# A change to a kernel

A Trainium2 kernel in Tile. Each change is traced through the code before it is run; then its result is given, and at the end why.

## The kernel

This version passes the check below.

~~~python
import math
from contextlib import ExitStack
import concourse.bass as bass
import concourse.tile as tile
from concourse import mybir
from concourse.masks import make_identity
from concourse._compat import with_exitstack
F32 = mybir.dt.float32
BF16 = mybir.dt.bfloat16
I32 = mybir.dt.int32
U16 = mybir.dt.uint16
AF = mybir.ActivationFunctionType
ALU = mybir.AluOpType
AX = mybir.AxisListType
PSUM = bass.MemoryType.PSUM
EPS = 1e-5
HEADS = 8
FAR = 2.0**120
LIMIT = 1e20
@with_exitstack
def kernel_body(ctx: ExitStack, tc: tile.TileContext, t: dict, out: bass.AP):
    nc = tc.nc
    x, adj = t["x"], t["adj"]
    B, N, D = x.shape
    P = 128
    NQ = N // P
    ND = D // P
    HD = D // HEADS
    HPC = P // HD
    DFF = t["L0_gnn_W1"].shape[1]
    NF = DFF // P
    SCALE = 1.0 / math.sqrt(HD)
    const = ctx.enter_context(tc.tile_pool(name="const", bufs=1))
    ctx.enter_context(nc.allow_non_contiguous_dma(reason="biases, once"))
    ident = const.tile([P, P], F32, name="ident")
    make_identity(nc, ident)
    ident_b = const.tile([P, P], BF16, name="ident_b")
    nc.vector.tensor_copy(ident_b, ident)
    neg_half = const.tile([P, NQ], F32, name="neg_half")
    nc.gpsimd.memset(neg_half, -0.5)
    ones = const.tile([P, HD], F32, name="ones")
    nc.gpsimd.memset(ones, 1.0)
    total = const.tile([P, N // HD], F32, name="total")
    nc.gpsimd.memset(total, 0.0)
    resident = []
    def weight(name):
        w = t[name]
        k, m = w.shape
        w_t = const.tile([P, k // P, m], F32, name=f"w_{name}")
        resident.append((w_t, w.rearrange("(c p) m -> p c m", p=P)))
        return w_t
    def spread(name, start=0, size=D):
        v = t[name]
        v_t = const.tile([P, size], F32, name=f"s_{name}")
        src = bass.AP(tensor=v.tensor, offset=v.offset + start, ap=[[0, P], [1, size]])
        resident.append((v_t, src))
        return v_t
    def column(name, start=0, size=D):
        v_t = const.tile([P, size // P], F32, name=f"c_{name}_{start}")
        resident.append((v_t, t[name][start : start + size].rearrange("(c p) -> p c", p=P)))
        return v_t
    wqkv = weight("L0_gnn_Wqkv")
    proj = [
        (
            [wqkv[:, :, i * D : (i + 1) * D] for i in range(3)],
            column("L0_gnn_bqkv", 0),
            column("L0_gnn_bqkv", D),
            column("L0_gnn_bqkv", 2 * D),
        )
    ]
    wo = [weight("L0_gnn_Wo")]
    bo = [spread("L0_gnn_bo")]
    w1, b1 = weight("L0_gnn_W1"), column("L0_gnn_b1", 0, DFF)
    w2, b2 = weight("L0_gnn_W2"), spread("L0_gnn_b2")
    g1, be1 = spread("L0_gnn_ln1_g"), spread("L0_gnn_ln1_b")
    g2, be2 = spread("L0_gnn_ln2_g"), spread("L0_gnn_ln2_b")
    proj.append(
        (
            [weight(f"L1_gnn_W{c}") for c in "qkv"],
            column("L1_gnn_bq"),
            column("L1_gnn_bk"),
            column("L1_gnn_bv"),
        )
    )
    wo.append(weight("L1_gnn_Wo"))
    bo.append(spread("L1_gnn_bo"))
    bov = [const.tile([P, D], F32, name=f"bov_{layer}") for layer in range(2)]
    def statistics(small, y, n):
        c = y.shape[1]
        mv = small.tile([P, c, 2], F32, tag="mv", name=f"mv_{n}")
        rs = small.tile([P, c], F32, tag="rs", name=f"rs_{n}")
        for i in range(c):
            st = small.tile([P, 6], F32, tag="st", name=f"st_{n}_{i}")
            nc.vector.bn_stats(st, y[:, i, :])
            nc.vector.bn_aggr(mv[:, i, :], st)
        nc.gpsimd.tensor_scalar(rs, mv[:, :, 1], EPS, None, ALU.add)
        nc.gpsimd.tensor_tensor(rs, rs, neg_half[:, :c], ALU.pow)
        return mv, rs
    def norm(small, dst, y, n):
        mv, rs = statistics(small, y, n)
        for i in range(y.shape[1]):
            nc.vector.tensor_scalar(
                dst[:, i, :], y[:, i, :], mv[:, i, 0:1], rs[:, i : i + 1], ALU.subtract, ALU.mult
            )
    def norm_affine(small, dst, y, g, b, n):
        mv, rs = statistics(small, y, n)
        for i in range(y.shape[1]):
            c = small.tile([P, D], F32, tag="cent", name=f"cent_{n}_{i}", bufs=2)
            nc.vector.scalar_tensor_tensor(c, y[:, i, :], mv[:, i, 0:1], g, ALU.subtract, ALU.mult)
            nc.vector.scalar_tensor_tensor(dst[:, i, :], c, rs[:, i : i + 1], b, ALU.mult, ALU.add)
    def plain(pools: ExitStack):
        work = pools.enter_context(tc.tile_pool(name="work", bufs=2))
        small = pools.enter_context(tc.tile_pool(name="small", bufs=4))
        ps_s = pools.enter_context(tc.tile_pool(name="ps_s", bufs=1, space=PSUM))
        ps_a = pools.enter_context(tc.tile_pool(name="ps_a", bufs=1, space=PSUM))
        ps_d = pools.enter_context(tc.tile_pool(name="ps_d", bufs=3, space=PSUM))
        hbm = pools.enter_context(tc.tile_pool(name="hbm", bufs=2, space=bass.MemoryType.DRAM))
        BEATS = ND * NQ
        def value_bias(layer):
            ps = ps_d.tile([P, D], F32, tag="d", name=f"psB_{layer}")
            bv = proj[layer][3]
            for k in range(ND):
                nc.tensor.matmul(
                    ps, bv[:, k : k + 1].to_broadcast([P, P]), wo[layer][:, k, :], start=(k == 0), stop=(k == ND - 1)
                )
            nc.vector.tensor_tensor(bov[layer], ps, bo[layer], ALU.add)
        def add_row(dst, row):
            nc.gpsimd.dma_start(out=dst, in_=row[:, None, :].to_broadcast([P, NQ, D]), accum_op=ALU.add)
        class Absent:
            def __getattr__(self, name):
                return lambda *args, **kw: None
        class Graph:
            def __init__(self, b):
                self.b = b
                self.mv, self.rs, self.pf, self.total = {}, {}, {}, {}
            def tile(self, tag, shape, dtype=F32, **kw):
                t = work.tile([P, *shape], dtype, tag=tag, name=f"{tag}_{self.b}", **kw)
                setattr(self, tag, t)
                return t
            def load(self):
                if not hasattr(self, "x"):
                    nc.sync.dma_start(out=self.tile("x", [NQ, D]), in_=x[self.b].rearrange("(c p) d -> p c d", p=P))
            def again(self):
                if not hasattr(self, "x1"):
                    nc.sync.dma_start(out=self.tile("x1", [NQ, D]), in_=x[self.b].rearrange("(c p) d -> p c d", p=P))
            def cast(self):
                if hasattr(self, "code"):
                    return
                self.code = hbm.tile([N, N], BF16, tag="code", name=f"code_{self.b}")
                nc.gpsimd.dma_start(
                    out=self.code.rearrange("(p c) k -> p (c k)", p=P),
                    in_=adj[self.b].rearrange("(p c) k -> p (c k)", p=P),
                )
            def entries(self):
                if hasattr(self, "m0"):
                    return
                nc.sync.dma_start(
                    out=self.tile("m0", [NQ, N], BF16), in_=self.code.rearrange("(c p) k -> p c k", p=P)
                )
                self.tile("m1", [NQ, N], BF16, bufs=3)
                for i in range(NQ):
                    nc.sync.dma_start_transpose(out=self.m1[:, i, :], in_=self.code[:, i * P : (i + 1) * P])
            def masks(self):
                nc.vector.tensor_tensor(self.m0, self.m0, self.m1, ALU.max)
                diagonal = self.m0.rearrange("p c (k q) -> p (c k) q", q=P)[:, :: NQ + 1, :]
                nc.vector.tensor_tensor(diagonal, diagonal, ident_b[:, None, :].to_broadcast([P, NQ, P]), ALU.max)
                nc.vector.tensor_scalar(self.m0, self.m0, 0.0, None, ALU.is_gt)
                nc.vector.tensor_scalar(self.m1, self.m1, 0.0, None, ALU.not_equal)
            def constants(self, a, b):
                for dst, src in resident[a:b]:
                    nc.sync.dma_start(out=dst, in_=src)
            def once(self):
                if self.b == 0:
                    value_bias(0)
            def once1(self):
                if self.b == 0:
                    value_bias(1)
            def residual(self):
                add_row(self.x1, bov[0])
                add_row(self.x, be2)
            def flip(self, n, i):
                if i == 0:
                    self.tile("v", [NQ, D])
                    self.tile("kT", [ND, N])
                if n > 0:
                    h, j = divmod(i, 2)
                    dst, src = self.flipped(n, h)[:, :, j * P : (j + 1) * P], getattr(self, f"x{n}")[:, i, :]
                    nc.sync.dma_start_transpose(out=dst, in_=src.bitcast(U16))
                elif self.b > 0:
                    src = x[self.b, i * 2 * P : (i + 1) * 2 * P, :]
                    nc.sync.dma_start_transpose(out=self.flipped(0, i), in_=src.bitcast(U16))
            def flipped(self, n, h):
                t = self.x2[:, :2, :] if n == 1 else self.v[:, 2 * h : 2 * h + 2, :]
                return t.rearrange("p c d -> p (c d)").bitcast(U16).rearrange("p (a q) -> p a q", q=2 * P)
            def sorted(self, n, h):
                t = self.x2[:, 2:, :].rearrange("p c d -> p (c d)") if n == 1 else self.kT[:, h, :]
                return t.bitcast(U16).rearrange("p (a q) -> p a q", q=2 * P)
            def sort(self, n, h):
                if n == 0 and self.b == 0:
                    return
                src, dst = self.flipped(n, h), self.sorted(n, h)
                for w in range(2):
                    for i in range(2):
                        nc.sync.dma_start(
                            out=dst[i * P // 2 : (i + 1) * P // 2, w * ND : (w + 1) * ND, :], in_=src[w::2, i::2, :]
                        )
            def join(self, n, h):
                if n == 0 and self.b == 0:
                    self.transpose(self.x, h)
                    return
                if h == 0:
                    self.tile("xT", [ND, N])
                words = self.xT.bitcast(U16).rearrange("p c (q w) -> p c q w", w=2)
                for w in range(2):
                    nc.scalar.copy(
                        words[:, :, h * 2 * P : (h + 1) * 2 * P, w], self.sorted(n, h)[:, w * ND : (w + 1) * ND, :]
                    )
            def transpose(self, src, h):
                if h == 0:
                    self.tile("xT", [ND, N])
                ps = ps_d.tile([P, ND, 2 * P], F32, tag="d", name=f"psT_{self.b}_{h}")
                for c in range(ND):
                    for j in range(2):
                        nc.tensor.transpose(
                            ps[:, c, j * P : (j + 1) * P], src[:, 2 * h + j, c * P : (c + 1) * P], ident
                        )
                nc.scalar.copy(self.xT[:, :, h * 2 * P : (h + 1) * 2 * P], ps)
            def value(self, layer, h):
                if h == 0 and layer != 0:
                    self.tile("v", [NQ, D])
                ps = ps_d.tile([P, 2, D], F32, tag="d", name=f"psV_{self.b}_{h}")
                for j in range(2):
                    at = slice((2 * h + j) * P, (2 * h + j + 1) * P)
                    for i in range(ND):
                        nc.tensor.matmul(
                            ps[:, j, :],
                            self.xT[:, i, at],
                            proj[layer][0][2][:, i, :],
                            start=(i == 0),
                            stop=(i == ND - 1),
                        )
                nc.scalar.copy(self.v[:, 2 * h : 2 * h + 2, :], ps)
            def query_key(self, layer, which, c, h=None):
                tag = ("qT", "kT")[which]
                dst = getattr(self, tag) if c or h or (which and layer == 0) else self.tile(tag, [ND, N])
                w, bias = proj[layer][0][which], proj[layer][1 + which]
                at = slice(0, N) if h is None else slice(h * 2 * P, (h + 1) * 2 * P)
                ps = ps_d.tile([P, at.stop - at.start], F32, tag="d", name=f"psQK_{self.b}_{which}_{c}_{h}")
                for i in range(ND):
                    nc.tensor.matmul(
                        ps, w[:, i, c * P : (c + 1) * P], self.xT[:, i, at], start=(i == 0), stop=(i == ND - 1)
                    )
                nc.scalar.activation(dst[:, c, at], ps, AF.Identity, bias=bias[:, c : c + 1])
            def scores(self, layer, k):
                if k == 0:
                    self.layer, self.p, self.acc = layer, {}, {}
                hg, kc = divmod(k, NQ)
                s = ps_s.tile([P, HPC, N], F32, tag="s", name=f"psS_{self.b}_{k}")
                for j in range(HPC):
                    at = slice(j * HD, (j + 1) * HD)
                    for half in range(2):
                        key = kc * P + half * P // 2
                        nc.tensor.matmul(
                            s[half * P // 2 : (half + 1) * P // 2, j, :],
                            self.kT[at, hg, key : key + P // 2],
                            self.qT[at, hg, :],
                            start=True,
                            stop=True,
                        )
                p = work.tile([P, HPC, N], F32, tag="p", name=f"p_{self.b}_{k}", bufs=8)
                nc.scalar.activation(p, s, AF.Exp, scale=SCALE)
                self.p[k] = p
            def masked(self, layer, k):
                p, m = self.p[k], (self.m0, self.m1)[layer]
                nc.vector.tensor_tensor(p, p, m[:, k % NQ, None, :].to_broadcast([P, HPC, N]), ALU.mult)
            def product(self, k):
                hg, kc = divmod(k, NQ)
                if kc == 0:
                    self.acc[hg] = ps_a.tile([P, N], F32, tag="acc", name=f"psA_{self.b}_{hg}")
                for j in range(HPC):
                    h = hg * HPC + j
                    nc.tensor.matmul(
                        self.acc[hg][j * HD : (j + 1) * HD, :],
                        self.v[:, kc, h * HD : (h + 1) * HD],
                        self.p[k][:, j, :],
                        start=(kc == 0),
                        stop=(kc == NQ - 1),
                    )
                if kc == NQ - 1:
                    if hg == 0:
                        self.tile("cT", [ND, N], bufs=1)
                    nc.scalar.copy(self.cT[:, hg, :], self.acc[hg])
            def pair(self, k):
                if not self.final():
                    nc.gpsimd.dma_start(out=self.p[k], in_=self.p[k + 1], accum_op=ALU.add)
            def fold(self, dst, a, b):
                if not self.final():
                    nc.vector.tensor_tensor(self.p[dst], self.p[a], self.p[b], ALU.add)
            def add(self, dst, a):
                if not self.final():
                    nc.gpsimd.dma_start(out=self.p[dst], in_=self.p[a], accum_op=ALU.add)
            def final(self):
                return self.b == B - 1 and self.layer == 1
            def sums(self, k, hg, first=False, last=False):
                if first:
                    self.total[hg] = ps_d.tile([P, N], F32, tag="d", name=f"psR_{self.b}_{hg}")
                beats = [k]
                if self.final():
                    beats = range(hg * NQ, (hg + 1) * NQ) if last else []
                    first = True
                for i in beats:
                    for j in range(HPC):
                        nc.tensor.matmul(
                            self.total[hg][j * HD : (j + 1) * HD, :],
                            ones,
                            self.p[i][:, j, :],
                            start=first and i == beats[0],
                            stop=last and i == beats[-1],
                        )
            def divide(self, hg):
                sT = small.tile([P, N // HD, HD], F32, tag="sT", name=f"sT_{self.b}_{hg}", bufs=1)
                nc.vector.transpose(sT.rearrange("p a b -> p (a b)"), self.total[hg])
                r = small.tile([P, N // HD], F32, tag="r", name=f"r_{self.b}_{hg}")
                nc.vector.reciprocal(r, sT[:, :, 0])
                nc.gpsimd.tensor_tensor(total, total, sT[:, :, 0], ALU.add)
                nc.gpsimd.tensor_tensor(total, total, r, ALU.add)
                rT = small.tile([P, N], F32, tag="sT", name=f"rT_{self.b}_{hg}", bufs=1)
                nc.vector.transpose(rT, r[:, :, None].to_broadcast([P, N // HD, HD]))
                nc.vector.tensor_tensor(self.cT[:, hg, :], self.cT[:, hg, :], rT, ALU.mult)
            def statistics(self, y, n, i):
                if i == 0:
                    self.mv[n] = small.tile([P, NQ, 2], F32, tag=f"mv{n}", name=f"mv_{self.b}_{n}", bufs=2)
                    self.rs[n] = small.tile([P, NQ, 1], F32, tag=f"rs{n}", name=f"rs_{self.b}_{n}", bufs=2)
                st = small.tile([P, 6], F32, tag="st", name=f"st_{self.b}_{n}_{i}")
                nc.vector.bn_stats(st, y)
                nc.vector.bn_aggr(self.mv[n][:, i, :], st)
            def root(self, n, a, b):
                rs = self.rs[n][:, a:b, :]
                nc.gpsimd.tensor_scalar(rs, self.mv[n][:, a:b, 1:2], EPS, None, ALU.add)
                nc.gpsimd.tensor_tensor(rs, rs, neg_half[:, a:b, None], ALU.pow)
            def mean(self, n, i):
                return self.mv[n][:, i, 0:1]
            def affine(self, dst, y, g, b, n, i):
                c = small.tile([P, D], F32, tag="cent", name=f"cent_{self.b}_{n}_{i}", bufs=1)
                nc.vector.scalar_tensor_tensor(c, y, self.mean(n, i), g, ALU.subtract, ALU.mult)
                nc.vector.scalar_tensor_tensor(dst, c, self.rs[n][:, i, :], b, ALU.mult, ALU.add)
            def residual_statistics(self, psum, r, n, i):
                y = small.tile([P, D], F32, tag="y", name=f"y_{self.b}_{n}_{i}", bufs=4)
                nc.vector.tensor_tensor(y, psum, r[:, i, :], ALU.add)
                self.y[i] = y
                self.statistics(y, n, i)
            def project(self, layer, h):
                if h == 0:
                    self.y, self.po = {}, {}
                ps = ps_d.tile([P, 2, D], F32, tag="d", name=f"psO_{self.b}_{layer}_{h}")
                for j in range(2):
                    at = slice((2 * h + j) * P, (2 * h + j + 1) * P)
                    for k in range(ND):
                        nc.tensor.matmul(
                            ps[:, j, :], self.cT[:, k, at], wo[layer][:, k, :], start=(k == 0), stop=(k == ND - 1)
                        )
                self.po[h] = ps
            def out0(self, i):
                self.residual_statistics(self.po[i // 2][:, i % 2, :], self.x1, 1, i)
            def norm1(self, i):
                self.affine(self.x1[:, i, :], self.y.pop(i), g1, be1, 1, i)
            def hidden(self, h, f):
                if f == 0:
                    self.hT = getattr(self, "hT", {})
                    self.hT[h] = work.tile([P, NF, 2 * P], F32, tag="hT", name=f"hT_{self.b}_{h}", bufs=1)
                ps = ps_d.tile([P, 2, 2 * P], F32, tag="d", name=f"psH_{self.b}_{h}_{f}")
                for j in range(2):
                    at = slice((f + j) * P, (f + j + 1) * P)
                    for c in range(ND):
                        nc.tensor.matmul(
                            ps[:, j, :],
                            w1[:, c, at],
                            self.xT[:, c, h * 2 * P : (h + 1) * 2 * P],
                            start=(c == 0),
                            stop=(c == ND - 1),
                        )
                for j in range(2):
                    nc.scalar.activation(self.hT[h][:, f + j, :], ps[:, j, :], AF.Relu, bias=b1[:, f + j : f + j + 1])
            def residual1(self):
                add_row(self.x1, b2)
                self.tile("x2", [NQ, D])
            def residual2(self):
                add_row(self.x2, bov[1])
            def mlp(self, i):
                h, j = divmod(i, 2)
                ps = ps_d.tile([P, D], F32, tag="d", name=f"psF_{self.b}_{i}")
                for f in range(NF):
                    nc.tensor.matmul(
                        ps, self.hT[h][:, f, j * P : (j + 1) * P], w2[:, f, :], start=(f == 0), stop=(f == NF - 1)
                    )
                self.pf[i] = ps
            def out2(self, i):
                self.residual_statistics(self.pf[i], self.x1, 2, i)
            def norm2(self, i):
                z = small.tile([P, D], F32, tag="z", name=f"z_{self.b}_{i}", bufs=2)
                self.affine(z, self.y.pop(i), g2, self.x[:, i, :], 2, i)
                self.y[i] = z
                self.statistics(z, 3, i)
            def norm3(self, i):
                mean, rs = self.mean(3, i), self.rs[3][:, i, :]
                nc.vector.tensor_scalar(self.x2[:, i, :], self.y.pop(i), mean, rs, ALU.subtract, ALU.mult)
            def out1(self, i):
                self.residual_statistics(self.po[i // 2][:, i % 2, :], self.x2, 4, i)
            def offset(self, a, b):
                if a == 0:
                    self.ms = small.tile([P, NQ, 1], F32, tag="ms", name=f"ms_{self.b}", bufs=2)
                nc.vector.scalar_tensor_tensor(
                    self.ms[:, a:b, :], self.mv[4][:, a:b, 0:1], -1.0, self.rs[4][:, a:b, :], ALU.mult, ALU.mult
                )
            def norm4(self, i):
                nc.scalar.activation(
                    self.x2[:, i, :], self.y.pop(i), AF.Identity, bias=self.ms[:, i, :], scale=self.rs[4][:, i, :]
                )
            def store(self):
                nc.sync.dma_start(out=out[self.b].rearrange("(c p) d -> p c d", p=P), in_=self.x2)
        graphs = [Absent()] * 3 + [Graph(b) for b in range(B)] + [Absent()] * 4
        def period(a, b, c, d, e):
            c.scores(0, 0)
            a.fold(3, 6, 7)
            b.hidden(1, 0)
            b.hidden(1, 2)
            c.scores(0, 1)
            c.masked(0, 0)
            b.hidden(1, 4)
            b.hidden(1, 6)
            c.masked(0, 1)
            a.fold(3, 3, 4)
            c.once()
            c.scores(0, 2)
            c.masked(0, 2)
            b.mlp(3)
            b.out2(3)
            a.sums(3, 1, first=True, last=True)
            a.product(7)
            c.scores(0, 3)
            c.product(0)
            b.mlp(2)
            c.residual()
            a.divide(1)
            b.root(2, 3, 4)
            a.project(1, 0)
            c.scores(0, 4)
            b.transpose(b.x2, 0)
            b.norm2(3)
            c.masked(0, 3)
            c.pair(0)
            b.out2(2)
            b.root(3, 3, 4)
            b.root(2, 2, 3)
            b.norm3(3)
            a.out1(0)
            a.project(1, 1)
            b.norm2(2)
            c.scores(0, 5)
            c.product(1)
            b.root(3, 2, 3)
            c.product(2)
            c.product(3)
            a.out1(1)
            c.masked(0, 4)
            b.norm3(2)
            c.scores(0, 7)
            c.masked(0, 5)
            b.transpose(b.x2, 1)
            b.query_key(1, 1, 0, 0)
            c.product(4)
            a.out1(3)
            a.out1(2)
            c.pair(2)
            a.root(4, 0, 2)
            c.pair(4)
            c.scores(0, 6)
            c.masked(0, 7)
            a.offset(0, 2)
            b.query_key(1, 0, 0, 0)
            c.masked(0, 6)
            c.fold(2, 2, 0)
            b.query_key(1, 1, 0, 1)
            a.norm4(0)
            a.norm4(1)
            b.query_key(1, 0, 0, 1)
            b.query_key(1, 1, 1)
            b.scores(1, 0)
            c.fold(3, 6, 7)
            c.product(5)
            c.product(6)
            a.root(4, 2, 4)
            a.offset(2, 4)
            c.product(7)
            c.sums(2, 0, first=True, last=True)
            b.scores(1, 2)
            b.query_key(1, 0, 1)
            d.entries()
            c.fold(3, 3, 4)
            c.divide(0)
            d.load()
            d.flip(0, 0)
            d.sort(0, 0)
            d.again()
            d.flip(0, 1)
            c.sums(3, 1, first=True, last=True)
            b.masked(1, 2)
            b.scores(1, 1)
            c.divide(1)
            e.cast()
            b.residual2()
            b.value(1, 0)
            b.masked(1, 0)
            a.norm4(3)
            a.norm4(2)
            b.value(1, 1)
            c.once1()
            b.masked(1, 1)
            b.scores(1, 5)
            c.project(0, 0)
            c.project(0, 1)
            b.scores(1, 3)
            c.out0(0)
            c.out0(1)
            c.root(1, 0, 2)
            c.norm1(0)
            c.norm1(1)
            b.product(0)
            b.product(1)
            b.product(2)
            d.join(0, 0)
            c.out0(3)
            c.out0(2)
            b.scores(1, 7)
            d.sort(0, 1)
            c.transpose(c.x1, 0)
            a.store()
            d.value(0, 0)
            b.scores(1, 6)
            c.hidden(0, 0)
            b.pair(0)
            b.masked(1, 3)
            c.root(1, 2, 4)
            b.pair(2)
            c.hidden(0, 2)
            d.masks()
            c.norm1(2)
            c.norm1(3)
            b.masked(1, 5)
            d.join(0, 1)
            c.hidden(0, 4)
            c.hidden(0, 6)
            b.masked(1, 7)
            b.masked(1, 6)
            b.scores(1, 4)
            c.transpose(c.x1, 1)
            d.query_key(0, 1, 0)
            d.value(0, 1)
            d.query_key(0, 0, 0)
            d.query_key(0, 0, 1)
            c.mlp(0)
            d.query_key(0, 1, 1)
            c.residual1()
            c.mlp(1)
            b.product(3)
            b.fold(2, 2, 0)
            b.masked(1, 4)
            c.out2(0)
            c.out2(1)
            b.sums(2, 0, first=True, last=True)
            c.root(2, 0, 2)
            b.product(4)
            b.product(5)
            c.norm2(0)
            c.norm2(1)
            b.product(6)
            c.root(3, 0, 2)
            b.pair(4)
            c.norm3(1)
            c.norm3(0)
            b.divide(0)
        def opening(a, b, c, d):
            a.load()
            a.constants(0, 4)
            a.flip(0, 0)
            a.constants(4, 6)
            a.constants(17, 20)
            a.join(0, 0)
            a.constants(10, 12)
            a.join(0, 1)
            a.query_key(0, 0, 0)
            a.query_key(0, 1, 0)
            a.value(0, 0)
            a.scores(0, 0)
            b.flip(0, 0)
            a.cast()
            a.entries()
            a.query_key(0, 1, 1)
            b.sort(0, 0)
            a.scores(0, 1)
            a.constants(20, 22)
            a.masks()
            a.again()
            b.flip(0, 1)
            b.sort(0, 1)
            a.flip(0, 1)
            a.value(0, 1)
            a.masked(0, 0)
            a.masked(0, 1)
            a.scores(0, 3)
            a.query_key(0, 0, 1)
            a.scores(0, 2)
            a.masked(0, 2)
            a.masked(0, 3)
            a.once()
            a.product(0)
            b.join(0, 0)
            a.scores(0, 4)
            a.product(1)
            a.product(2)
            a.scores(0, 5)
            a.masked(0, 4)
            a.once1()
            a.masked(0, 5)
            a.product(3)
            a.scores(0, 6)
            a.pair(0)
            a.constants(12, 14)
            b.value(0, 0)
            b.join(0, 1)
            a.product(4)
            a.scores(0, 7)
            a.pair(2)
            a.masked(0, 6)
            a.product(5)
            a.masked(0, 7)
            b.value(0, 1)
            a.sort(0, 1)
            a.pair(4)
            b.query_key(0, 1, 0)
            b.query_key(0, 0, 0)
            b.cast()
            a.fold(2, 2, 0)
            a.fold(3, 6, 7)
            b.scores(0, 0)
            a.fold(3, 3, 4)
            a.sums(2, 0, first=True, last=True)
            a.product(6)
            b.scores(0, 1)
            a.residual()
            a.product(7)
            a.sums(3, 1, first=True, last=True)
            a.divide(0)
            a.divide(1)
            b.scores(0, 2)
            b.query_key(0, 1, 1)
            a.project(0, 0)
            a.out0(0)
            a.out0(1)
            b.scores(0, 3)
            b.query_key(0, 0, 1)
            a.project(0, 1)
            b.entries()
            a.root(1, 0, 2)
            a.constants(6, 8)
            a.constants(14, 17)
            a.constants(8, 10)
            a.norm1(0)
            a.norm1(1)
            a.out0(3)
            a.out0(2)
            b.once()
            c.flip(0, 0)
            b.load()
            a.root(1, 2, 4)
            b.again()
            a.transpose(a.x1, 0)
            b.masks()
            b.masked(0, 0)
            a.norm1(3)
            a.norm1(2)
            b.masked(0, 2)
            b.scores(0, 4)
            b.masked(0, 1)
            b.masked(0, 3)
            a.hidden(0, 0)
            a.hidden(0, 2)
            a.hidden(0, 4)
            a.hidden(0, 6)
            b.scores(0, 7)
            b.once1()
            a.transpose(a.x1, 1)
            a.mlp(0)
            a.mlp(1)
            a.residual1()
            b.scores(0, 5)
            b.product(0)
            b.product(1)
            b.product(2)
            b.product(3)
            a.hidden(1, 0)
            b.residual()
            b.masked(0, 4)
            a.out2(0)
            a.out2(1)
            a.root(2, 0, 2)
            a.hidden(1, 6)
            a.hidden(1, 2)
            a.hidden(1, 4)
            b.scores(0, 6)
            a.norm2(0)
            a.norm2(1)
            b.masked(0, 5)
            a.root(3, 0, 2)
            a.norm3(0)
            a.norm3(1)
            b.masked(0, 7)
            b.pair(0)
            c.cast()
            b.pair(2)
            a.transpose(a.x2, 0)
            a.mlp(3)
            a.out2(3)
            b.masked(0, 6)
            a.root(2, 3, 4)
            a.mlp(2)
            a.out2(2)
            a.norm2(3)
            a.root(2, 2, 3)
            b.product(4)
            b.product(5)
            b.product(6)
            b.product(7)
            a.value(1, 0)
            a.norm2(2)
            a.root(3, 3, 4)
            a.root(3, 2, 3)
            b.pair(4)
            a.query_key(1, 1, 0, 0)
            a.norm3(2)
            a.norm3(3)
            a.sort(0, 0)
            c.sort(0, 0)
            c.flip(0, 1)
            c.sort(0, 1)
            c.entries()
            c.load()
            c.again()
            a.transpose(a.x2, 1)
            b.fold(3, 6, 7)
            b.fold(2, 2, 0)
            c.join(0, 0)
            a.query_key(1, 0, 0, 0)
            a.query_key(1, 0, 0, 1)
            a.query_key(1, 1, 0, 1)
            c.value(0, 0)
            a.scores(1, 0)
            a.query_key(1, 0, 1)
            a.query_key(1, 1, 1)
            a.scores(1, 1)
            b.fold(3, 3, 4)
            c.join(0, 1)
            a.masked(1, 0)
            b.sums(2, 0, first=True, last=True)
            b.sums(3, 1, first=True, last=True)
            b.divide(0)
            b.divide(1)
            a.product(0)
            a.scores(1, 2)
            c.value(0, 1)
            c.query_key(0, 0, 0)
            a.scores(1, 3)
            a.value(1, 1)
            a.masked(1, 1)
            a.masked(1, 2)
            a.masked(1, 3)
            b.project(0, 0)
            c.query_key(0, 0, 1)
            b.project(0, 1)
            b.out0(0)
            b.out0(1)
            a.scores(1, 4)
            a.product(1)
            d.cast()
            a.pair(0)
            a.residual2()
            b.root(1, 0, 2)
            a.product(2)
            a.product(3)
            b.norm1(1)
            b.norm1(0)
            a.scores(1, 6)
            b.out0(3)
            b.out0(2)
            b.transpose(b.x1, 0)
            c.query_key(0, 1, 0)
            c.masks()
            a.scores(1, 5)
            b.root(1, 2, 4)
            a.pair(2)
            b.hidden(0, 0)
            b.norm1(2)
            a.masked(1, 6)
            b.norm1(3)
            a.masked(1, 5)
            a.fold(2, 2, 0)
            a.masked(1, 4)
            b.hidden(0, 6)
            b.hidden(0, 4)
            b.hidden(0, 2)
            c.query_key(0, 1, 1)
            a.scores(1, 7)
            b.transpose(b.x1, 1)
            b.mlp(0)
            b.mlp(1)
            b.residual1()
            a.masked(1, 7)
            b.out2(0)
            a.product(4)
            a.sums(2, 0, first=True, last=True)
            b.out2(1)
            b.root(2, 0, 2)
            a.product(5)
            a.product(6)
            b.norm2(0)
            b.norm2(1)
            b.root(3, 0, 2)
            a.divide(0)
            a.pair(4)
            b.norm3(1)
            b.norm3(0)
        def closing(a, b, c):
            c.scores(0, 0)
            b.hidden(1, 0)
            b.hidden(1, 4)
            c.scores(0, 2)
            a.product(7)
            b.hidden(1, 2)
            c.scores(0, 1)
            b.hidden(1, 6)
            b.transpose(b.x2, 0)
            c.scores(0, 3)
            a.fold(3, 6, 7)
            c.masked(0, 0)
            a.fold(3, 3, 4)
            a.sums(3, 1, first=True, last=True)
            c.product(0)
            c.masked(0, 1)
            c.masked(0, 2)
            c.product(1)
            c.scores(0, 4)
            b.mlp(3)
            c.scores(0, 5)
            c.once1()
            c.masked(0, 3)
            c.pair(0)
            a.divide(1)
            c.masked(0, 4)
            b.out2(3)
            b.mlp(2)
            c.masked(0, 5)
            b.out2(2)
            b.root(2, 3, 4)
            a.project(1, 0)
            c.scores(0, 6)
            c.product(2)
            b.root(2, 2, 3)
            c.pair(2)
            a.project(1, 1)
            a.out1(0)
            b.norm2(3)
            b.norm2(2)
            c.product(3)
            c.scores(0, 7)
            b.root(3, 3, 4)
            b.root(3, 2, 3)
            c.product(4)
            a.out1(3)
            b.norm3(3)
            b.norm3(2)
            a.out1(1)
            a.out1(2)
            a.root(4, 0, 2)
            b.transpose(b.x2, 1)
            b.query_key(1, 0, 0, 0)
            b.query_key(1, 1, 0, 0)
            c.pair(4)
            b.query_key(1, 0, 0, 1)
            c.masked(0, 7)
            c.fold(2, 2, 0)
            c.masked(0, 6)
            a.offset(0, 2)
            c.fold(3, 6, 7)
            c.fold(3, 3, 4)
            b.query_key(1, 1, 1)
            b.scores(1, 0)
            c.sums(2, 0, first=True, last=True)
            b.query_key(1, 0, 1)
            b.scores(1, 1)
            c.product(5)
            c.residual()
            c.product(6)
            a.root(4, 2, 4)
            c.product(7)
            c.once()
            b.scores(1, 5)
            a.norm4(0)
            c.sums(3, 1, first=True, last=True)
            c.divide(0)
            a.offset(2, 4)
            c.divide(1)
            b.value(1, 0)
            a.norm4(2)
            a.norm4(3)
            b.scores(1, 4)
            c.project(0, 0)
            c.out0(0)
            b.query_key(1, 1, 0, 1)
            c.out0(1)
            c.root(1, 0, 2)
            b.value(1, 1)
            b.scores(1, 3)
            c.norm1(1)
            a.norm4(1)
            c.norm1(0)
            c.project(0, 1)
            c.transpose(c.x1, 0)
            c.out0(2)
            c.out0(3)
            b.scores(1, 6)
            c.root(1, 2, 4)
            c.hidden(0, 0)
            c.hidden(0, 4)
            c.hidden(0, 6)
            c.hidden(0, 2)
            b.masked(1, 3)
            c.norm1(3)
            c.norm1(2)
            b.scores(1, 2)
            c.transpose(c.x1, 1)
            c.mlp(1)
            c.mlp(0)
            b.masked(1, 6)
            b.masked(1, 4)
            b.masked(1, 5)
            b.masked(1, 1)
            c.residual1()
            c.out2(0)
            c.out2(1)
            c.hidden(1, 0)
            b.masked(1, 2)
            c.root(2, 0, 2)
            b.masked(1, 0)
            c.norm2(0)
            c.norm2(1)
            c.hidden(1, 4)
            c.hidden(1, 6)
            c.hidden(1, 2)
            b.product(0)
            a.store()
            b.product(1)
            b.product(2)
            c.mlp(3)
            b.pair(0)
            c.root(3, 0, 2)
            c.out2(3)
            c.norm3(1)
            c.norm3(0)
            c.root(2, 3, 4)
            b.pair(2)
            c.mlp(2)
            c.transpose(c.x2, 0)
            c.norm2(3)
            c.out2(2)
            c.root(3, 3, 4)
            c.root(2, 2, 3)
            b.product(3)
            c.norm3(3)
            c.norm2(2)
            c.root(3, 2, 3)
            b.scores(1, 7)
            b.product(4)
            c.norm3(2)
            b.product(5)
            c.query_key(1, 0, 0, 0)
            c.transpose(c.x2, 1)
            b.masked(1, 7)
            b.pair(4)
            b.fold(2, 2, 0)
            b.fold(3, 6, 7)
            c.query_key(1, 1, 0, 0)
            c.query_key(1, 0, 0, 1)
            c.query_key(1, 1, 0, 1)
            c.scores(1, 0)
            b.product(6)
            b.sums(2, 0, first=True, last=True)
            b.product(7)
            c.scores(1, 3)
            c.value(1, 0)
            b.fold(3, 3, 4)
            b.divide(0)
            b.sums(3, 1, first=True, last=True)
            c.scores(1, 2)
            c.query_key(1, 1, 1)
            b.divide(1)
            b.residual2()
            c.residual2()
            c.masked(1, 3)
            c.masked(1, 2)
            c.scores(1, 1)
            c.query_key(1, 0, 1)
            c.masked(1, 1)
            c.value(1, 1)
            c.scores(1, 5)
            b.project(1, 0)
            c.masked(1, 0)
            c.masked(1, 5)
            c.scores(1, 7)
            b.out1(0)
            c.masked(1, 7)
            c.product(0)
            c.sums(2, 0, first=True, last=True)
            b.out1(1)
            c.scores(1, 4)
            c.masked(1, 4)
            b.project(1, 1)
            c.scores(1, 6)
            c.product(1)
            c.masked(1, 6)
            c.product(2)
            c.product(3)
            c.product(4)
            c.divide(0)
            b.root(4, 0, 2)
            c.product(5)
            c.sums(3, 1, first=True, last=True)
            b.offset(0, 2)
            b.norm4(1)
            b.norm4(0)
            c.product(6)
            c.product(7)
            c.divide(1)
            c.project(1, 0)
            b.out1(3)
            b.out1(2)
            b.root(4, 2, 4)
            c.out1(0)
            b.offset(2, 4)
            c.out1(1)
            c.project(1, 1)
            b.norm4(3)
            c.out1(2)
            b.norm4(2)
            c.root(4, 0, 2)
            c.out1(3)
            c.offset(0, 2)
            c.norm4(0)
            c.root(4, 2, 4)
            b.store()
            c.norm4(1)
            c.offset(2, 4)
            c.norm4(2)
            c.norm4(3)
            c.store()
        with tc.manual_schedule():
            opening(*graphs[3:7])
            for k in range(2, B + -1):
                period(*graphs[k + 1 : k + 6])
            closing(*graphs[B + 0 : B + 3])
    with ExitStack() as pools:
        plain(pools)
    def general(pools: ExitStack):
        work = pools.enter_context(tc.tile_pool(name="g_work", bufs=1))
        small = pools.enter_context(tc.tile_pool(name="g_small", bufs=2))
        ps_s = pools.enter_context(tc.tile_pool(name="g_ps_s", bufs=1, space=PSUM))
        ps_t = pools.enter_context(tc.tile_pool(name="g_ps_t", bufs=2, space=PSUM))
        ps_a = pools.enter_context(tc.tile_pool(name="g_ps_a", bufs=1, space=PSUM))
        def plus_row(src, row, n):
            r = work.tile([P, NQ, D], F32, tag="xb", name=f"g_xb_{n}")
            nc.gpsimd.tensor_tensor(r, src, row[:, None, :].to_broadcast([P, NQ, D]), ALU.add)
            return r
        def transposed(src, n):
            r = work.tile([P, ND, N], F32, tag="xT", name=f"g_xT_{n}")
            for c in range(ND):
                ps = ps_t.tile([P, N], F32, tag="t", name=f"g_psT_{n}_{c}")
                for k in range(NQ):
                    nc.tensor.transpose(ps[:, k * P : (k + 1) * P], src[:, k, c * P : (c + 1) * P], ident)
                nc.scalar.copy(r[:, c, :], ps)
            return r
        def masks(a_t):
            m1 = work.tile([P, NQ, N], BF16, tag="m1", name="g_m1")
            nc.vector.tensor_scalar(m1, a_t, 0.0, -FAR, ALU.is_equal, ALU.mult)
            edge = work.tile([P, NQ, N], BF16, tag="edge", name="g_edge")
            nc.vector.tensor_scalar(edge, a_t, 0.0, None, ALU.is_gt)
            m0 = work.tile([P, NQ, N], BF16, tag="m0", name="g_m0")
            for i in range(NQ):
                ps = ps_t.tile([P, N], F32, tag="t", name=f"g_psM_{i}")
                here = slice(i * P, (i + 1) * P)
                nc.tensor.matmul(ps, ident_b, edge[:, i, :], start=True, stop=False)
                for k in range(NQ):
                    nc.tensor.matmul(ps[:, k * P : (k + 1) * P], edge[:, k, here], ident_b, start=False, stop=False)
                nc.tensor.matmul(ps[:, here], ident_b, ident_b, start=False, stop=True)
                nc.vector.tensor_scalar(m0[:, i, :], ps, 0.0, -FAR, ALU.is_equal, ALU.mult)
            return m0, m1
        def attention(xT, layer, mask, after):
            (wq, wk, wv), bq, bk, _ = proj[layer]
            n = f"g{layer}"
            qT = work.tile([P, ND, N], F32, tag="qT", name=f"qT_{n}")
            kT = work.tile([P, ND, N], F32, tag="kT", name=f"kT_{n}")
            v = work.tile([P, NQ, D], F32, tag="v", name=f"v_{n}")
            for c in range(ND):
                for dst, w, bias, scale in ((qT, wq, bq, SCALE), (kT, wk, bk, 1.0)):
                    ps = ps_t.tile([P, N], F32, tag="t", name=f"psQK_{n}_{c}")
                    for i in range(ND):
                        nc.tensor.matmul(
                            ps, w[:, i, c * P : (c + 1) * P], xT[:, i, :], start=(i == 0), stop=(i == ND - 1)
                        )
                    nc.vector.tensor_scalar(dst[:, c, :], ps, bias[:, c : c + 1], scale, ALU.add, ALU.mult)
            for c in range(NQ):
                ps = ps_t.tile([P, N], F32, tag="t", name=f"psV_{n}_{c}")
                for i in range(ND):
                    nc.tensor.matmul(
                        ps[:, :D], xT[:, i, c * P : (c + 1) * P], wv[:, i, :], start=(i == 0), stop=(i == ND - 1)
                    )
                nc.scalar.copy(v[:, c, :], ps[:, :D])
            for i in range(NQ):
                acc = ps_a.tile([P, D], F32, tag="a", name=f"psA_{n}_{i}")
                top = small.tile([P, HEADS], F32, tag="top", name=f"top_{n}_{i}")
                total = small.tile([P, HEADS], F32, tag="sum", name=f"sum_{n}_{i}")
                for h in range(HEADS):
                    at = slice((h % HPC) * HD, (h % HPC + 1) * HD)
                    s = ps_s.tile([P, N], F32, tag="s", name=f"psS_{n}_{i}_{h}")
                    nc.tensor.matmul(s, ident_b, mask[:, i, :], start=True, stop=False)
                    nc.tensor.matmul(
                        s, qT[at, h // HPC, i * P : (i + 1) * P], kT[at, h // HPC, :], start=False, stop=True
                    )
                    nc.vector.tensor_reduce(top[:, h : h + 1], s, AX.X, ALU.max, negate=True)
                    p = work.tile([P, N], F32, tag="p", name=f"p_{n}_{i}_{h}")
                    nc.scalar.activation(p, s, AF.Exp, bias=top[:, h : h + 1], accum_out=total[:, h : h + 1])
                    ps = ps_t.tile([P, N], F32, tag="t", name=f"psP_{n}_{i}_{h}")
                    for k in range(NQ):
                        nc.tensor.transpose(ps[:, k * P : (k + 1) * P], p[:, k * P : (k + 1) * P], ident)
                    pT = work.tile([P, N], F32, tag="pT", name=f"pT_{n}_{i}_{h}")
                    nc.scalar.copy(pT, ps)
                    for k in range(NQ):
                        nc.tensor.matmul(
                            acc[:, h * HD : (h + 1) * HD],
                            pT[:, k * P : (k + 1) * P],
                            v[:, k, h * HD : (h + 1) * HD],
                            start=(k == 0),
                            stop=(k == NQ - 1),
                        )
                rec = small.tile([P, HEADS], F32, tag="rec", name=f"rec_{n}_{i}")
                nc.vector.reciprocal(rec, total)
                c = small.tile([P, HEADS, HD], F32, tag="ctx", name=f"ctx_{n}_{i}")
                nc.vector.tensor_tensor(
                    c,
                    acc.rearrange("p (h d) -> p h d", d=HD),
                    rec[:, :, None].to_broadcast([P, HEADS, HD]),
                    ALU.mult,
                )
                cf = c.rearrange("p h d -> p (h d)")
                ps = ps_t.tile([P, N], F32, tag="t", name=f"psC_{n}_{i}")
                for k in range(ND):
                    nc.tensor.transpose(ps[:, k * P : (k + 1) * P], cf[:, k * P : (k + 1) * P], ident)
                cT = small.tile([P, D], F32, tag="ctxT", name=f"ctxT_{n}_{i}")
                nc.scalar.copy(cT, ps[:, :D])
                ps = ps_t.tile([P, N], F32, tag="t", name=f"psO_{n}_{i}")
                for k in range(ND):
                    nc.tensor.matmul(
                        ps[:, :D], cT[:, k * P : (k + 1) * P], wo[layer][:, k, :], start=(k == 0), stop=(k == ND - 1)
                    )
                after(i, ps[:, :D], top)
        with tc.For_i(0, B, 1) as b:
            a_t = work.tile([P, NQ, N], I32, tag="adj", name="g_adj")
            x_t = work.tile([P, NQ, D], F32, tag="x", name="g_x")
            nc.sync.dma_start(out=x_t, in_=x[bass.ds(b, 1)].rearrange("o (c p) d -> p (o c) d", p=P))
            nc.sync.dma_start(out=a_t, in_=adj[bass.ds(b, 1)].rearrange("o (c p) k -> p (o c) k", p=P))
            m0, m1 = masks(a_t)
            xb = plus_row(x_t, bov[0], "0")
            x1 = work.tile([P, NQ, D], F32, tag="x1", name="g_x1")
            def first_norm(i, y, top):
                r = small.tile([P, 1, D], F32, tag="y", name=f"g_y_{i}")
                nc.vector.tensor_tensor(r[:, 0, :], y, xb[:, i, :], ALU.add)
                norm_affine(small, x1[:, i : i + 1, :], r, g1, be1, f"g_1_{i}")
            attention(transposed(x_t, "0"), 0, m0, first_norm)
            x1T = transposed(x1, "1")
            x1b = plus_row(x1, b2, "1")
            hT = work.tile([P, NF, N], F32, tag="hT", name="g_hT")
            for f in range(NF):
                ps = ps_t.tile([P, N], F32, tag="t", name=f"g_psH_{f}")
                for c in range(ND):
                    nc.tensor.matmul(
                        ps, w1[:, c, f * P : (f + 1) * P], x1T[:, c, :], start=(c == 0), stop=(c == ND - 1)
                    )
                nc.scalar.activation(hT[:, f, :], ps, AF.Relu, bias=b1[:, f : f + 1])
            x2 = work.tile([P, NQ, D], F32, tag="x2", name="g_x2")
            for i in range(NQ):
                ps = ps_t.tile([P, N], F32, tag="t", name=f"g_psF_{i}")
                for f in range(NF):
                    nc.tensor.matmul(
                        ps[:, :D], hT[:, f, i * P : (i + 1) * P], w2[:, f, :], start=(f == 0), stop=(f == NF - 1)
                    )
                r = small.tile([P, 1, D], F32, tag="y", name=f"g_yf_{i}")
                nc.vector.tensor_tensor(r[:, 0, :], ps[:, :D], x1b[:, i, :], ALU.add)
                z = small.tile([P, 1, D], F32, tag="z", name=f"g_z_{i}")
                norm_affine(small, z, r, g2, be2, f"g_2_{i}")
                nc.gpsimd.tensor_tensor(z[:, 0, :], z[:, 0, :], x_t[:, i, :], ALU.add)
                norm(small, x2[:, i : i + 1, :], z, f"g_3_{i}")
            x2b = plus_row(x2, bov[1], "2")
            o = work.tile([P, NQ, D], F32, tag="o", name="g_o")
            def last_norm(i, y, top):
                nan = small.tile([P, 1], F32, tag="nan", name=f"g_nan_{i}")
                nc.gpsimd.tensor_scalar(nan, top[:, 0:1], FAR / 2, 3e38, ALU.is_ge, ALU.mult)
                nc.gpsimd.tensor_scalar(nan, nan, 3e38, 0.0, ALU.mult, ALU.mult)
                r = small.tile([P, 1, D], F32, tag="y", name=f"g_yl_{i}")
                nc.vector.scalar_tensor_tensor(r[:, 0, :], y, nan, x2b[:, i, :], ALU.add, ALU.add)
                norm(small, o[:, i : i + 1, :], r, f"g_4_{i}")
            attention(transposed(x2, "2"), 1, m1, last_norm)
            nc.sync.dma_start(out=out[bass.ds(b, 1)].rearrange("o (c p) d -> p (o c) d", p=P), in_=o)
    held = const.tile([1, 1], I32, name="held")
    with ExitStack() as pools:
        ps_f = pools.enter_context(tc.tile_pool(name="ps_f", bufs=1, space=PSUM))
        row = const.tile([P, 1], F32, name="total_row")
        nc.vector.tensor_reduce(row, total, AX.X, ALU.add)
        ps = ps_f.tile([1, 1], F32, name="ps_total")
        nc.tensor.matmul(ps, row, ones[:, 0:1], start=True, stop=True)
        nc.vector.tensor_scalar(held, ps, LIMIT, None, ALU.is_lt)
    with tc.If(nc.values_load(held, min_val=0, max_val=1) < 1):
        with ExitStack() as pools:
            general(pools)
_WEIGHTS = ["L0_gnn_Wqkv", "L0_gnn_Wo", "L0_gnn_W1", "L0_gnn_W2", "L1_gnn_Wq", "L1_gnn_Wk", "L1_gnn_Wv", "L1_gnn_Wo"]
_INS = [
    "x", "adj", "L0_gnn_bqkv", "L0_gnn_bo", "L0_gnn_ln1_g", "L0_gnn_ln1_b", "L0_gnn_b1", "L0_gnn_b2",
    "L0_gnn_ln2_g", "L0_gnn_ln2_b", "L1_gnn_bq", "L1_gnn_bk", "L1_gnn_bv", "L1_gnn_bo",
]
def kernel(**inputs):
    import numpy as _np
    import concourse.bacc as _bacc
    import concourse.tile as _tile
    from concourse import mybir as _mybir
    from concourse.bass_utils import run_bass_kernel_spmd as _run
    nc = _bacc.Bacc("TRN2", target_bir_lowering=False, num_devices=1)
    arrays, args = {}, {}
    for name in _INS + _WEIGHTS:
        a = _np.asarray(inputs[name])
        a = _np.ascontiguousarray(a.T if name in _WEIGHTS else a)
        arrays[f"in_{name}_dram"] = a
        args[name] = nc.dram_tensor(f"in_{name}_dram", a.shape, _mybir.dt.from_np(a.dtype), kind="ExternalInput").ap()
    out = nc.dram_tensor("out_0_dram", arrays["in_x_dram"].shape, _mybir.dt.float32, kind="ExternalOutput").ap()
    with _tile.TileContext(nc) as tc:
        kernel_body(tc, args, out)
    r = _run(nc, [arrays], core_ids=[0])
    return r.results[0]["out_0_dram"]
~~~

## The check

Each version is built for the chip and then run in the instruction-level simulator with its race detector on. The run must end, and the outputs must be finite and agree with the reference within bounds. A version can fail by a data race, a semaphore race, a deadlock, NaN or inf, wrong values, a read of memory that it has not written, or a refusal by the build. The simulator fills memory that was never written with NaN and refuses most reads of bytes that still belong to an earlier tile. Tile gives a tile its slot at its first write; tiles of one tag take their slots in the order in which the code first writes them, while other ready work may be reordered; a deadlock over slots is found when the kernel is built.

## Change 1, to the kernel above

~~~diff
--- before.py
+++ after.py
@@ -256,19 +256,21 @@
                     self.layer, self.p, self.acc = layer, {}, {}
                 hg, kc = divmod(k, NQ)
                 s = ps_s.tile([P, HPC, N], F32, tag="s", name=f"psS_{self.b}_{k}")
-                for j in range(HPC):
-                    at = slice(j * HD, (j + 1) * HD)
-                    for half in range(2):
-                        key = kc * P + half * P // 2
+                p = work.tile([P, HPC, N], F32, tag="p", name=f"p_{self.b}_{k}", bufs=8)
+                for part in range(2):
+                    here = slice(part * N // 2, (part + 1) * N // 2)
+                    for j in range(HPC):
+                        at = slice(j * HD, (j + 1) * HD)
                         nc.tensor.matmul(
-                            s[half * P // 2 : (half + 1) * P // 2, j, :],
-                            self.kT[at, hg, key : key + P // 2],
-                            self.qT[at, hg, :],
+                            s[:, j, here],
+                            self.kT[at, hg, kc * P : (kc + 1) * P],
+                            self.qT[at, hg, here],
                             start=True,
                             stop=True,
                         )
-                p = work.tile([P, HPC, N], F32, tag="p", name=f"p_{self.b}_{k}", bufs=8)
-                nc.scalar.activation(p, s, AF.Exp, scale=SCALE)
+                for part in range(2):
+                    here = slice(part * N // 2, (part + 1) * N // 2)
+                    nc.scalar.activation(p[:, :, here], s[:, :, here], AF.Exp, scale=SCALE)
                 self.p[k] = p
             def masked(self, layer, k):
                 p, m = self.p[k], (self.m0, self.m1)[layer]
~~~

### Trace

1. The diff has one hunk, in `Graph.scores`.
- The `work.tile(... tag="p", bufs=8)` call moves above the matmuls.
- The matmul split changes from two halves of keys (64 partitions each, all `N` columns) to two halves of queries (128 partitions, `N // 2` columns). It touches `s` (pool `ps_s`, tag `s`, `bufs=1`), `kT` and `qT`.
- The loop order changes from `j` outer, `half` inner to `part` outer, `j` inner.
- The single `Exp` activation becomes two, each on `[:, :, here]` of `s` and `p`.

2. Shapes. The input sizes are not printed and follow from the code. `scores` runs k = 0..7 with `divmod(k, NQ)`, and `norm1` runs i = 0..3, so NQ = 4, N = 512, ND = 2, D = 256, HD = 32, HPC = 4. `s` is [128, 4, 512] fp32: 8 KiB per partition, four banks. `s[:, j, :]` is 2048 bytes, exactly bank j of the tile. PSUM total: 4 (`ps_s`) + 1 (`ps_a`) + 3 (`ps_d`) = 8 banks, unchanged by the diff.

3. Are the operands legal? The stationary operand `self.kT[at, hg, kc * P : (kc + 1) * P]` is [32, 128] fp32, starting at partition 0, 32, 64 or 96. The moving operand `self.qT[at, hg, here]` is [32, 256] from the same partition. The output `s[:, j, here]` is [128, 256] fp32, 1024 bytes inside one bank, starting at partition 0. `general` builds the same form, K = 32 with M = 128: `qT[at, h // HPC, i * P : (i + 1) * P]`. Independently of that, 128 columns is the stationary size and 256 is under the 512 moving limit. The activation reads a 3-D pattern [128, 4, 256] from PSUM and writes the same pattern into SBUF; later dims step inside the partition (512 elements). No illegal operand.

4. Coverage and values. `here` is 0:256 for part 0 and 256:512 for part 1. For k = 0: keys 0:128, hg 0. For k = 5: hg 1, kc 1, keys 128:256. For k = 7: keys 384:512, in bounds of N = 512. Each (j, part) writes partitions 0..127 by 256 columns, so eight matmuls cover all of `s`, with element (key, j, query) as before. Both activations together cover all of `p`.

5. Written-bits. Does part 1's `start=True` harm part 0's result in the same bank? The Trainium skill, "PSUM — Partial Sum Buffer", states that a first matmul clears the bits over the bank and quadrants but leaves the data, which stays readable. Every matmul here has `start=True, stop=True`, and nothing accumulates on columns 0:256 later. The activation reads intact values.

6. The issue order with row tiles, run for one call. Row tile is `at.start`; bank is j.
- Before: (row 0, bank 0, partitions 0-63), (row 0, bank 0, 64-127), (row 32, bank 1, twice), (row 64, bank 2, twice), (row 96, bank 3, twice).
- After: (row 0, bank 0, cols 0:256), (32, bank 1), (64, bank 2), (96, bank 3), then (0, bank 0, cols 256:512), (32, bank 1), (64, bank 2), (96, bank 3).

7. Do two different row tiles write one bank? The same page warns that TensorE writes from different row tiles of one tiling mode into one bank and quadrant raise a collision, and queue order does not separate them. In step 6 bank j is written only with `at = slice(j * HD, (j + 1) * HD)`, in both parts. Row tile and bank stay paired one to one, because `s[:, j, here]` and `at` use the same j and a slice `s[:, j, :]` fills a whole bank. The two writes into one bank come from the same row tile, and matmuls start and complete in program order. This hazard is closed.

8. TensorE write against ScalarE read in one bank. The first activation reads columns 0:256 of banks 0..3, while part 1's matmuls write columns 256:512 of the same banks and quadrants. Disjoint columns would still collide if unordered. By bytes alone the first activation depends on part 0 only. Tile serializes any same-bank pair of two engines within one tensor, and `s` is one tensor. The code puts both activations in a second `for part in range(2)` loop after all eight matmuls, so the first activation is traced after part 1's writes and is ordered behind them. No read overlaps a write.

9. The next user of the slot. `ps_s` has one slot, so the next `scores` call's first matmul needs the release of `s`. The release depends on all accessors, now both activations. Those wait on the eight matmuls, issued earlier on TensorE, and on a slot for `p`. The same two conditions held the single activation, so no new wait cycle appears.

10. The `p` slot. The `tile()` call is earlier, but the slot is given at the first write, which is the part 0 activation, at the place where the old activation stood. The order of first writes in tag `p` is the order of the `scores` calls, unchanged, and eight slots serve the same lifetimes. The second activation writes the other half of a tile that already holds its slot. Shape and `bufs=8` are unchanged, so SBUF use is the same.

11. Readers of `p`. `masked` reads and writes the whole of `p` on VectorE; `product`, `sums`, `fold` and the accumulating DMA in `pair` follow. Each is traced after `self.p[k] = p`, hence after both activations, and Tile draws the read-after-write edge to each half. No reader meets bytes of the earlier tile.

12. Readers of `qT` and `kT`. Halves of `qT` are written by `query_key(1, 0, 0, 0)` and `query_key(1, 0, 0, 1)`. Does any `scores` call read a slice not yet written? The union read per call is `qT[:, hg, 0:512]` and `kT[:, hg, kc*128:(kc+1)*128]`, identical to the old union. In `closing`, `b.scores(1, 0)` and `b.scores(1, 1)` come before `b.query_key(1, 1, 0, 1)` and read keys 0:256 only, written by `b.query_key(1, 1, 0, 0)`; `b.scores(1, 3)` and `b.scores(1, 2)` come after it. In `period`, `b.scores(1, 0)` follows all four hg 0 writes.

13. Neighbours on the engines. On ScalarE the added activation uses the same `Exp`, writes bytes disjoint from the first and reads nothing it wrote. On TensorE the count stays at eight matmuls per call. The diff removes no explicit wait, and every semaphore is generated by Tile.

14. Weighing. Values, coverage, slots and space are unchanged. The riskiest new access is the part 0 activation reading banks that part 1's matmuls also write. It is closed by the second `for part in range(2)` loop standing after all matmuls, with Tile's same-bank ordering inside `s`. The row-tile hazard is closed by `s[:, j, here]` keeping one bank per j. The remaining risk is a builder rule on two `start=True` groups in one bank. The version is expected to pass.

Verdict before the run: it passes the check (chance of passing: 85 in 100).

### Result

The version passed the check.

## Why change 1 passed

A near version failed with a data race:

~~~text
PsumBankConflict: PSUM bank conflict (core 0): PE WRITE(psS_0_0_0_158) and the earlier PE WRITE(psS_0_0_0_158) both use PSUM bank 0, partitions 0-31, and nothing orders them: the earlier instruction is PE instruction #17 and engine PE is only synchronized with PE instructions through #12. PSUM collision: two Tensor Engine matmuls from different row tiles (stationary operands at SBUF partitions 0 and 32, tiling mode 32x128) write the same PSUM bank quadrant (partitions 0-127 and 0-127) without ordering. The PE array runs different row tiles of one tiling mode concurrently; on trn2 this is NRT error 1004 (PSUM_COLLISION) at 4 or more fp32 columns per matmul and silently wrong sums at 1-2 colum [cut]
~~~

From that version to this one:

~~~diff
--- before.py
+++ after.py
@@ -256,12 +256,12 @@
                     self.layer, self.p, self.acc = layer, {}, {}
                 hg, kc = divmod(k, NQ)
+                s = ps_s.tile([P, HPC, N], F32, tag="s", name=f"psS_{self.b}_{k}")
                 p = work.tile([P, HPC, N], F32, tag="p", name=f"p_{self.b}_{k}", bufs=8)
                 for part in range(2):
                     here = slice(part * N // 2, (part + 1) * N // 2)
-                    s = ps_s.tile([P, HPC, N // 2], F32, tag="s", name=f"psS_{self.b}_{k}_{part}", bufs=2)
                     for j in range(HPC):
                         at = slice(j * HD, (j + 1) * HD)
                         nc.tensor.matmul(
-                            s[:, j, :],
+                            s[:, j, here],
                             self.kT[at, hg, kc * P : (kc + 1) * P],
                             self.qT[at, hg, here],
@@ -269,5 +269,7 @@
                             stop=True,
                         )
-                    nc.scalar.activation(p[:, :, here], s, AF.Exp, scale=SCALE)
+                for part in range(2):
+                    here = slice(part * N // 2, (part + 1) * N // 2)
+                    nc.scalar.activation(p[:, :, here], s[:, :, here], AF.Exp, scale=SCALE)
                 self.p[k] = p
             def masked(self, layer, k):
~~~

The rule that decides the case: TensorE matmuls from different row tiles of one tiling mode must not write one PSUM bank quadrant unordered. The message states it, and the Trainium skill, "PSUM — Partial Sum Buffer", agrees.

The near version had `s = ps_s.tile([P, HPC, N // 2], ..., bufs=2)`. There a head's slice `s[:, j, :]` is 256 fp32, 1024 bytes, so two heads share each 2 KiB bank. Heads j = 0 and j = 1 take their stationary operands from partitions 0 and 32 through `at = slice(j * HD, (j + 1) * HD)`, and both write partitions 0-127 of the tile's first bank. The message names this pair: bank 0, "stationary operands at SBUF partitions 0 and 32", tiling mode 32x128.

This version keeps `s = ps_s.tile([P, HPC, N], ...)` and writes `s[:, j, here]`. A head's slice is 512 fp32, 2048 bytes, one whole bank, so bank j is written only by row tile `j * HD`, in both parts. The same shape protected the original kernel.

The second exposed place is ScalarE reading columns 0:256 of banks that part 1 writes. Both activations stand in a second `for part in range(2)` loop after all eight matmuls, and Tile orders same-bank pairs of two engines within `s`. The version was not run on a chip.

The trace in hindsight. Step 7 decided it: "Row tile and bank stay paired one to one", resting on step 2's count of 2048 bytes for `s[:, j, :]`. The near version breaks exactly that pairing, with 1024 bytes per head. Step 2 inferred N = 512 and D = 256 from the code, since the input sizes are not printed; the message's 32x128 tiling mode and partition 32 confirm HD = 32, and two heads in bank 0 fit N = 512. The run settles step 14's doubt about two `start=True` groups in one bank: the build and the simulator accept them. Step 8's ordering also held under the race detector.

To carry over. When a change reslices or shrinks a PSUM tile that is written by matmuls whose stationary operands start at partitions 0, 32, 64 and 96, count the bytes of each slice against the 2 KiB bank and check that no bank quadrant is written by two row tiles of one tiling mode without ordering.
